# Batch-0 prologue reordered across the Tensor, Scalar, Vector and GpSimd engines, with the first score products started bank by bank

A Trainium2 kernel in raw Bass, reviewed for correctness before it was run.

## The reference

~~~python
import numpy as np
import jax
import jax.numpy as jnp
def _softmax(x, axis=-1):
    return jax.nn.softmax(x, axis=axis)
def _gelu(x):
    return jax.nn.gelu(x, approximate=True)
def _silu(x):
    return jax.nn.silu(x)
def _sigmoid(x):
    return jax.nn.sigmoid(x)
def _layernorm(x, axis=-1, eps=1e-05):
    m = jnp.mean(x, axis=axis, keepdims=True)
    v = jnp.var(x, axis=axis, keepdims=True)
    return (x - m) / jnp.sqrt(v + eps)
def _scatter_add(tgt, idx, src, axis=0):
    return tgt.at[idx].add(src)
def _segment_sum(src, seg, n):
    return jax.ops.segment_sum(src, seg, n)
kernel_name = 'mk_xattn_seq_d1_seqx_r2_b455df'
def setup_inputs(seed: int=0):
    np.random.seed(seed)
    _w = jnp.asarray
    def _rec_inputs():
        import jax
        import jax.numpy as jnp
        _rk = jax.random.key(seed)
        x = -0.0003929 + 0.9999 * jax.random.normal(jax.random.fold_in(_rk, 1), (16, 512, 512), jnp.float32)
        _lenS = 512 - jax.random.randint(jax.random.fold_in(_rk, 7), (16,), 0, max(1, 512 // 4) + 1, jnp.int32)
        _lenS2 = 512 - jax.random.randint(jax.random.fold_in(_rk, 8), (16,), 0, max(1, 512 // 4) + 1, jnp.int32)
        _ctx_768P = jax.random.normal(jax.random.fold_in(_rk, 11), (16, 16, 384), jnp.float32)
        _ctx_768c = jax.random.dirichlet(jax.random.fold_in(_rk, 511), 0.3 * jnp.ones((16,), jnp.float32), (16, 512))
        _ctx_768t = jnp.einsum('bsk,bkd->bsd', _ctx_768c, _ctx_768P)
        _ctx_768t = _ctx_768t * jax.lax.rsqrt(jnp.mean(jnp.square(_ctx_768t)) + 1e-12) * 0.953939
        ctx_768 = -5.15168e-05 + 0.999825 * (_ctx_768t + 0.3 * jax.random.normal(jax.random.fold_in(_rk, 611), (16, 512, 384), jnp.float32))
        return (x, ctx_768)
    x, ctx_768 = _rec_inputs()
    def _L0_xattn_setup():
        import jax, jax.numpy as jnp
        import numpy as np
        D_TEXT, D_AUDIO, D_HID = (512, 384, 512)
        EPS = 1e-05
        def layer_norm(x, gamma, beta):
            mu = jnp.mean(x, axis=-1, keepdims=True)
            var = jnp.mean(jnp.square(x - mu), axis=-1, keepdims=True)
            return (x - mu) * jax.lax.rsqrt(var + EPS) * gamma + beta
        key = jax.random.key(seed)
        ks = jax.random.split(key, 8)
        B, L, S = (16, 512, 1024)
        def xavier(k, shape):
            bound = np.sqrt(6.0 / (shape[0] + shape[1]))
            return jax.random.uniform(k, shape, jnp.float32, -bound, bound)
        return {'H_l': jax.random.normal(ks[0], (B, L, D_TEXT), jnp.float32), 'H_a': jax.random.normal(ks[1], (B, S, D_AUDIO), jnp.float32), 'W_text': xavier(ks[2], (D_TEXT, D_HID)), 'b_text': jnp.zeros((D_HID,), jnp.float32), 'W_audio': xavier(ks[3], (D_AUDIO, D_HID)), 'b_audio': jnp.zeros((D_HID,), jnp.float32), 'W_out': xavier(ks[4], (D_HID, D_HID)), 'b_out': jnp.zeros((D_HID,), jnp.float32), 'g1': jnp.ones((D_HID,), jnp.float32), 'beta1': jnp.zeros((D_HID,), jnp.float32), 'g2': jnp.ones((D_HID,), jnp.float32), 'beta2': jnp.zeros((D_HID,), jnp.float32), 'g_out': jnp.ones((D_HID,), jnp.float32), 'beta_out': jnp.zeros((D_HID,), jnp.float32)}
    _L0_xattn_all = _L0_xattn_setup()
    _L0_xattn_in = {k: v for k, v in _L0_xattn_all.items() if k in ('W_text', 'b_text', 'W_audio', 'b_audio', 'W_out', 'b_out', 'g1', 'beta1', 'g2', 'beta2', 'g_out', 'beta_out')}
    del _L0_xattn_all
    return {'x': x, 'ctx_768': ctx_768, 'L0_xattn_W_text': _L0_xattn_in['W_text'], 'L0_xattn_b_text': _L0_xattn_in['b_text'], 'L0_xattn_W_audio': _L0_xattn_in['W_audio'], 'L0_xattn_b_audio': _L0_xattn_in['b_audio'], 'L0_xattn_W_out': _L0_xattn_in['W_out'], 'L0_xattn_b_out': _L0_xattn_in['b_out'], 'L0_xattn_g1': _L0_xattn_in['g1'], 'L0_xattn_beta1': _L0_xattn_in['beta1'], 'L0_xattn_g2': _L0_xattn_in['g2'], 'L0_xattn_beta2': _L0_xattn_in['beta2'], 'L0_xattn_g_out': _L0_xattn_in['g_out'], 'L0_xattn_beta_out': _L0_xattn_in['beta_out']}
def reference(x, ctx_768, L0_xattn_W_text, L0_xattn_b_text, L0_xattn_W_audio, L0_xattn_b_audio, L0_xattn_W_out, L0_xattn_b_out, L0_xattn_g1, L0_xattn_beta1, L0_xattn_g2, L0_xattn_beta2, L0_xattn_g_out, L0_xattn_beta_out):
    import jax
    import jax.numpy as jnp
    def _L0_xattn_ref(H_l, H_a, W_text, b_text, W_audio, b_audio, W_out, b_out, g1, beta1, g2, beta2, g_out, beta_out):
        import jax, jax.numpy as jnp
        import numpy as np
        D_TEXT, D_AUDIO, D_HID = (512, 384, 512)
        EPS = 1e-05
        def layer_norm(x, gamma, beta):
            mu = jnp.mean(x, axis=-1, keepdims=True)
            var = jnp.mean(jnp.square(x - mu), axis=-1, keepdims=True)
            return (x - mu) * jax.lax.rsqrt(var + EPS) * gamma + beta
        text_p = jnp.einsum('bld,dh->blh', H_l, W_text) + b_text
        audio_p = jnp.einsum('bsd,dh->bsh', H_a, W_audio) + b_audio
        Q = layer_norm(text_p, g1, beta1)
        K = layer_norm(audio_p, g2, beta2)
        V = audio_p
        scale = 1.0 / np.sqrt(D_HID).astype(np.float32)
        scores = jnp.einsum('blh,bsh->bls', Q, K) * scale
        alpha = jax.nn.softmax(scores, axis=-1)
        H_hyper = jnp.einsum('bls,bsh->blh', alpha, V)
        H_hyper = jnp.einsum('blh,hk->blk', H_hyper, W_out) + b_out
        return layer_norm(H_hyper + H_l, g_out, beta_out)
    x = _L0_xattn_ref(x, ctx_768, L0_xattn_W_text, L0_xattn_b_text, L0_xattn_W_audio, L0_xattn_b_audio, L0_xattn_W_out, L0_xattn_b_out, L0_xattn_g1, L0_xattn_beta1, L0_xattn_g2, L0_xattn_beta2, L0_xattn_g_out, L0_xattn_beta_out)
    return x
_drawn_inputs = setup_inputs
def setup_inputs(seed=0):
    import zlib
    import numpy as np
    out = dict(_drawn_inputs(seed))
    spreads = {'L0_xattn_b_text': (0.0, 0.521),
     'L0_xattn_b_audio': (0.0, 0.1),
     'L0_xattn_b_out': (0.0, 0.1),
     'L0_xattn_g1': (1.0, 0.2),
     'L0_xattn_beta1': (0.0, 0.511),
     'L0_xattn_g2': (1.0, 0.2),
     'L0_xattn_beta2': (0.0, 0.8),
     'L0_xattn_g_out': (1.0, 0.2),
     'L0_xattn_beta_out': (0.0, 0.1)}
    factors = {}
    for name, (base, spread) in spreads.items():
        noise = np.random.default_rng([zlib.crc32(name.encode()), seed]).standard_normal(out[name].shape)
        drawn = base * np.exp(spread * noise) if base else spread * noise
        out[name] = jnp.asarray(drawn.astype(out[name].dtype))
    for name, factor in factors.items():
        out[name] = (out[name] * factor).astype(out[name].dtype)
    return out
~~~

## The kernel before

This version passed the check below.

Parts that the change does not touch are left out, as marked.

~~~python
import concourse.bass as bass
from concourse import mybir
from contextlib import ExitStack
def cross_attention(nc, x_rows, x_cols, ctx_rows, ctx_cols, w_text, b_text, b_text_col, w_audio, w_audio_t, b_audio, b_audio_col,
                    w_out, b_out, g1, beta1, g2, beta2, g_out, beta_out, out):
    f32 = mybir.dt.float32
    f32r = mybir.dt.float32r
    ALU = mybir.AluOpType
    ACT = mybir.ActivationFunctionType
    AX = mybir.AxisListType
    P = 128
    BATCHES, _, ROWS_H = x_rows.shape
    H = w_out.shape[1]
    D = w_audio.shape[0]
    T = ROWS_H // H
    L = T * P
    KH = H // P
    KD = D // P
    assert T == 4 and KH == 4 and L == 512
    SCALE = float(H) ** -0.5
    EPS = 1e-5
    DMA = 16
# ... lines 23 to 25 left out
    with ctx:
        def sb(name, shape, dt=f32):
            return ctx.enter_context(nc.sbuf_tensor(name, shape, dt))
        def sem(name):
            return ctx.enter_context(nc.semaphore(name))
# ... lines 31 to 42 left out
        MINUS_HALF, EPSILON, ZERO, ONE = range(4)
# ... lines 44 to 53 left out
        diag_hi, diag_lo = sb("diag_hi", [P, T, P], f32r), sb("diag_lo", [P, T, P], f32r)
        qT_hi, qT_lo = sb("qT_hi", [P, KH, L], f32r), sb("qT_lo", [P, KH, L], f32r)
        kT_hi, kT_lo = sb("kT_hi", [P, KH, L], f32r), sb("kT_lo", [P, KH, L], f32r)
        pT_hi, pT_lo = sb("pT_hi", [P, T, L], f32r), sb("pT_lo", [P, T, L], f32r)
        pcT_hi, pcT_lo = cT_hi, cT_lo
# ... lines 59 to 63 left out
        bank = [ctx.enter_context(nc.psum_tensor(f"bank{i}", [P, 512], f32)) for i in range(8)]
        A, B = bank[0:4], bank[4:8]
# ... lines 66 to 68 left out
        ba_row, bt_row = squares[:, 0, :], squares[:, 1, :]
        audio_squares0 = xT_in
        s_wt = [sem(f"wt_landed{c}") for c in range(KH)]
        s_wa = [sem(f"wa_landed{c}") for c in range(KD)]
# ... lines 73 to 85 left out
        s_wvmm, s_resmm = sem("wv_product"), sem("res_product")
        s_wvhi, s_wvlo, s_res = sem("wv_hi_made"), sem("wv_lo_made"), sem("res_row_made")
        s_xTin, s_cTin, s_cin = sem("xT_landed"), sem("cT_landed"), sem("c_landed")
        s_xin = [sem(f"x_tile{t}_landed") for t in range(T)]
# ... lines 90 to 93 left out
        class Side:
            def __init__(self, name, inT, in_hi, in_lo, w_hi, w_lo, chunks, raw, hi, lo, bias, g, beta):
# ... lines 96 to 111 left out
                self.spread = sem(name + "_rstd_spread")
                self.normed = sem(name + "_normed")
                self.affine = sem(name + "_affine")
                self.hi_made, self.lo_made = sem(name + "_hi"), sem(name + "_lo")
        audio = Side("audio", cT_in, cT_hi, cT_lo, wa_hi, wa_lo, KD, k_raw, kT_hi, kT_lo, 0, G2, BETA2)
        text = Side("text", xT_in, xT_hi, xT_lo, wt_hi, wt_lo, KH, q_raw, qT_hi, qT_lo, 1, G1, BETA1)
        s_smm, s_smax, s_sbias, s_exp = (
            sem("scores_product"), sem("scores_max"), sem("scores_bias"), sem("exp_made"))
        s_pinv = sem("p_inv_made")
# ... lines 121 to 130 left out
        def _(sp):
# ... lines 132 to 174 left out
            def last_stores(b):
                for t in (1, 2, 3, 0):
                    if t:
                        sp.wait_ge(s_yout_last, t)
                    else:
                        sp.wait_ge(s_yout, done(b, T, 0))
                    store(b, t)
# ... lines 182 to 186 left out
            for t in range(T):
                sp.wait_ge(s_stored[t], DMA * BATCHES)
        @block.tensor
        def _(pe):
            def product(psum, pairs, chunks, before_chunk=lambda k: None, after_chunk=lambda k: None):
                for k in range(chunks):
                    before_chunk(k)
                    for n, (l, r) in enumerate(pairs):
                        last = nc.tensor.matmul(psum, l(k), r(k), start=(k == 0 and n == 0),
                                                stop=(k == chunks - 1 and n == len(pairs) - 1))
                    if k < chunks - 1:
                        after_chunk(k)
                return last
            def halves(t, left_hi, left_lo, right_hi, right_lo):
                rows = slice(t * P, (t + 1) * P)
                lh, ll = (lambda k: left_hi[:, k, rows]), (lambda k: left_lo[:, k, rows])
                rh, rl = (lambda k: right_hi[:, k, :]), (lambda k: right_lo[:, k, :])
                return [(lh, rh), (lh, rl), (ll, rh)]
            def tile_product(t, left_hi, left_lo, right_hi, right_lo, chunks, psum, before_chunk=lambda k: None):
                return product(psum, halves(t, left_hi, left_lo, right_hi, right_lo), chunks, before_chunk)
            def project_as_cut(side, banks, in_hi_made, in_lo_made, w_hi_made, w_lo_made):
                for k in range(side.chunks):
                    for n in range(3):
                        if n == 0:
                            pe.wait_ge(in_hi_made, k + 1)
                            pe.wait_ge(w_hi_made, k + 1)
                        elif n == 1:
                            pe.wait_ge(in_lo_made, k + 1)
                            pe.wait_ge(w_lo_made, k + 1)
                        for c in range(KH):
                            l, r = halves(c, side.w_hi, side.w_lo, side.in_hi, side.in_lo)[n]
                            last = nc.tensor.matmul(banks[c][:, :], l(k), r(k), start=(k == 0 and n == 0),
                                                    stop=(k == side.chunks - 1 and n == 2))
                            if k == side.chunks - 1 and n == 2:
                                last.then_inc(side.product_made, 1)
            def project(side, c, after_chunk=lambda k: None):
                product(B[c][:, :], halves(c, side.w_hi, side.w_lo, side.in_hi, side.in_lo), side.chunks,
                        after_chunk=after_chunk).then_inc(side.product_made, 1)
            def project_audio(b, reused=True):
                pe.wait_ge(s_cTlo, done(b, KD, KD - 1))
                for c in range(KH):
                    if reused:
                        pe.wait_ge(s_y, done(b - 2, T, c))
                    elif c == 0:
                        pe.wait_ge(s_wvlo, KD)
                    project(audio, c)
            def project_text(b, c, after_chunk=lambda k: None):
                pe.wait_ge(s_xTlo, done(b, KH, KH - 1))
                pe.wait_ge(audio.biased, done(b, KH, c))
                project(text, c, after_chunk)
            def sum_partitions(side, b, bank, last_reader):
                pe.wait_ge(*last_reader)
                pe.wait_ge(side.fold_made, done(b, 2, 1))
                nc.tensor.matmul(bank[:, 0:L // 32], same_of_32[:, :], side.folded[:, :], start=True,
                                 stop=True).then_inc(side.summed, 1)
            def spread(side, b, bank):
                pe.wait_ge(side.diag_made, done(b, 2, 1))
                for diag in (diag_hi, diag_lo):
                    last = nc.tensor.matmul(bank[:, :], ones[:, :], diag[:, :, :].rearrange("p t i -> p (t i)"),
                                            start=(diag is diag_hi), stop=(diag is diag_lo))
                last.then_inc(side.spread, 1)
            def set_up_product(k, left, psum, ready):
                last = nc.tensor.matmul(psum, left, wo_in[:, k, :], start=(k == 0), stop=(k == KH - 1))
                if k == KH - 1:
                    last.then_inc(ready, 1)
            def first_scores():
                pe.wait_ge(s_res, 1)
                for k in range(KH):
                    pe.wait_ge(audio.lo_made, k + 1)
                    pe.wait_ge(text.lo_made, k + 1)
                    for t in range(T):
                        for n, (l, r) in enumerate(halves(t, qT_hi, qT_lo, kT_hi, kT_lo)):
                            last = nc.tensor.matmul(A[t][:, :], l(k), r(k), start=(k == 0 and n == 0),
                                                    stop=(k == KH - 1 and n == 2))
                        if k == KH - 1:
                            last.then_inc(s_smm, 1)
            def scores(b, after_tile=lambda t: None):
                pe.wait_ge(text.lo_made, done(b, KH, 0))
                def chunk(k):
                    pe.wait_ge(audio.lo_made, done(b, KH, k))
                    if k:
                        pe.wait_ge(text.lo_made, done(b, KH, k))
                for t in range(T):
                    tile_product(t, qT_hi, qT_lo, kT_hi, kT_lo, KH, A[t][:, :],
                                 chunk if t == 0 else lambda k: None).then_inc(s_smm, 1)
                    after_tile(t)
            def transpose_probs(b, t, j, bank):
                return nc.tensor.transpose(bank[:, t * P:(t + 1) * P], work[:, t, j * P:(j + 1) * P], ident[:, :])
            def probs_t(b):
                pe.wait_ge(s_exp, done(b, T, T - 1))
                for j in range(T):
                    for t in range(T):
                        last = transpose_probs(b, t, j, A[j])
                    last.then_inc(s_ptr, 1)
            def probs_t_of_tile(b, t):
                pe.wait_ge(s_y, done(b - 1, T, T - 1))
                pe.wait_ge(s_exp, done(b, T, t))
                for j in range(T):
                    last = transpose_probs(b, t, j, B[j])
                    if t == T - 1:
                        last.then_inc(s_ptr, 1)
            def probs_ctx(b, i, by_tile=False, after_chunk=lambda k: None):
                pe.wait_ge(s_clo, done(b, T, T - 1))
                def chunk(j):
                    if by_tile or j == 0:
                        pe.wait_ge(s_plo, done(b, T, j if by_tile else T - 1))
                d = slice(i * P, (i + 1) * P)
                ch, cl = (lambda j: c_hi[:, j, d]), (lambda j: c_lo[:, j, d])
                ph, pl = (lambda j: pT_hi[:, j, :]), (lambda j: pT_lo[:, j, :])
                product(A[i][:, :], [(ch, ph), (cl, ph), (ch, pl)], T, chunk, after_chunk).then_inc(s_pcmm, 1)
            def output(b, tiles, next1=True):
                def chunk(k):
                    pe.wait_ge(s_pclo, done(b, KD, k))
                for t in tiles:
                    if next1:
                        pe.wait_ge(text.biased, done(b + 1, KH, t))
                    else:
                        pe.wait_ge(s_plo, done(b, T, T - 1))
                    tile_product(t, pcT_hi, pcT_lo, wv_hi, wv_lo, KD, B[t][:, :],
                                 chunk if t == 0 else lambda k: None).then_inc(s_omm, 1)
            project_as_cut(text, B, s_xThi, s_xTlo, s_wthi, s_wtlo)
            project_as_cut(audio, A, s_cThi, s_cTlo, s_wahi, s_walo)
            pe.wait_ge(s_waT, DMA)
            pe.wait_ge(s_wo, DMA)
            for i in range(KD):
                pe.wait_ge(text.biased, i + 1)
                for k in range(KH):
                    set_up_product(k, waT_in[:, k, i * P:(i + 1) * P], B[i][:, :], s_wvmm)
                    if (i, k) == (0, 0):
                        sum_partitions(text, 0, B[3], (text.biased, KH))
                    elif (i, k) == (1, 0):
                        pe.wait_ge(s_ones, 1)
                        spread(text, 0, B[3])
                    elif (i, k) == (2, 0):
                        sum_partitions(audio, 0, A[3], (audio.biased, KH))
                    elif (i, k) == (2, 3):
                        spread(audio, 0, A[3])
            pe.wait_ge(s_bacols, 1)
# ... lines 325 to 327 left out
            def step(b, first=False):
                if first:
                    first_scores()
                else:
                    scores(b)
                project_audio(b + 1, reused=not first)
# ... lines 334 to 337 left out
                project_text(b + 1, 2)
                project_text(b + 1, 3, lambda k: k == 0 and spread(audio, b + 1, A[3]))
                probs_ctx(b, 0)
                probs_ctx(b, 1, after_chunk=lambda k: k == 2 and sum_partitions(
                    text, b + 1, A[3], (audio.normed, done(b + 1, KH, KH - 1))))
                probs_ctx(b, 2)
                spread(text, b + 1, A[3])
                output(b, range(T))
            def last_step(b):
                scores(b, lambda t: t > 1 and probs_t_of_tile(b, t - 2))
                probs_t_of_tile(b, T - 2)
                probs_t_of_tile(b, T - 1)
# ... lines 350 to 357 left out
        def _(act):
# ... lines 359 to 383 left out
            def square(side, b, chunks, squares=squares, first=False):
                if side is text and 0 in chunks and not first:
                    act.wait_ge(audio.fold_made, done(b, 2, 1))
                for c in chunks:
                    act.wait_ge(side.biased, done(b, KH, c))
                    nc.scalar.activation(squares[:, c, :], side.raw[:, c, :], ACT.Square).then_inc(side.squared, 1)
            def variance(side, b, bank):
                act.wait_ge(side.summed, done(b, 1, 0))
                for g in range(4):
                    group = slice(32 * g, 32 * g + 32)
                    nc.scalar.activation(side.var[group, :],
                                         bank[group, 0:L // 32].rearrange("p (t g) -> p g t", g=4)[:, g, :],
                                         ACT.Identity, scale=1.0 / H,
                                         bias=consts[group, EPSILON, 0:1]).then_inc(side.var_made, 1)
            def cut_rstd(side, b):
                act.wait_ge(side.rstd_made, done(b, 1, 0))
                nc.scalar.activation(side.rstd_hi[:, :], side.rstd[:, :], ACT.Copy).then_inc(side.rstd_hi_made, 1)
            def affine_chunk(side, b, c):
                act.wait_ge(side.normed, done(b, KH, c))
                nc.scalar.activation(side.raw[:, c, :], side.raw[:, c, :], ACT.Identity,
                                     scale=cols[:, side.g, c:c + 1],
                                     bias=cols[:, side.beta, c:c + 1]).then_inc(side.affine, 1)
            def cut_chunk(side, b, c):
                act.wait_ge(side.affine, done(b, KH, c))
                nc.scalar.activation(side.hi[:, c, :], side.raw[:, c, :], ACT.Copy).then_inc(side.hi_made, 1)
            def affine(side, b, chunks=range(KH + 1)):
                for c in chunks:
                    if c < KH:
                        affine_chunk(side, b, c)
                    if c:
                        cut_chunk(side, b, c - 1)
            def exps(b, tiles):
                for t in tiles:
# ... lines 417 to 425 left out
                act.wait_ge(s_pcmm, done(b, KD, i))
                nc.scalar.activation(pcT_hi[:, i, :], A[i][:, :], ACT.Copy).then_inc(s_pchi, 1)
            def norm_y(b, tiles=range(T), by_tile=False):
                for t in tiles:
                    if by_tile or t == 0:
                        act.wait_ge(s_ybias, done(b, 1, t))
                    nc.scalar.activation(y[:, t, :], y[:, t, :], ACT.Identity, scale=y_rstd[:, t:t + 1],
                                         bias=y_bias[:, t:t + 1]).then_inc(s_yn, 1)
            def first_audio_hi(c):
                first_hi(audio, c, wa_in, wa_hi, KH + 2, s_cT0, s_cThi, s_wahi)
            for c in range(KH):
                first_hi(text, c, wt_in, wt_hi, 0, s_xT0, s_xThi, s_wthi)
            first_audio_hi(0)
            act.wait_ge(s_wtlo, KH)
            act.wait_ge(s_bcent, 2)
            first_bias(text, 0, B)
            first_bias(text, 1, B)
            first_square(text, 0, squares)
            first_audio_hi(1)
            first_bias(text, 2, B)
            first_square(text, 1, squares)
            first_bias(text, 3, B)
            first_audio_hi(2)
            first_square(text, 2, squares)
            first_square(text, 3, squares)
            act.wait_ge(s_walo, KD)
            act.wait_ge(s_xTlo, KH)
            act.wait_ge(s_const, 4)
            first_bias(audio, 0, A)
            first_bias(audio, 1, A)
            variance(text, 0, B[3])
            first_square(audio, 0, audio_squares0)
            first_bias(audio, 2, A)
            cut_rstd(text, 0)
            first_square(audio, 1, audio_squares0)
            first_bias(audio, 3, A)
            first_square(audio, 2, audio_squares0)
            first_square(audio, 3, audio_squares0)
            affine_chunk(text, 0, 0)
            affine_chunk(text, 0, 1)
            cut_chunk(text, 0, 0)
            variance(audio, 0, A[3])
            affine_chunk(text, 0, 2)
            cut_rstd(audio, 0)
            cut_chunk(text, 0, 1)
            affine_chunk(text, 0, 3)
            cut_chunk(text, 0, 2)
            affine_chunk(audio, 0, 0)
            cut_chunk(audio, 0, 0)
            cut_chunk(text, 0, 3)
            for c in range(1, KH):
                affine_chunk(audio, 0, c)
                cut_chunk(audio, 0, c)
            for i in range(KD):
                act.wait_ge(s_wvmm, i + 1)
                nc.scalar.activation(wv_hi[:, i, :], B[i][:, :], ACT.Copy).then_inc(s_wvhi, 1)
            cut_xT(1, range(KH))
            def step(b, first=False, next1=True, next2=True):
                if next1:
                    if not first:
                        act.wait_ge(s_omm, done(b - 1, T, T - 1))
                    cut_cT(b + 1)
                if not next1:
                    cut_c(b)
                exps(b, (0,) if next1 else (0, 1))
                if not first:
                    norm_y(b - 1, (0, 1))
                exps(b, (1,) if next1 else (2,))
                if not first:
                    norm_y(b - 1, (2, 3))
                exps(b, (2, 3) if next1 else (3,))
                if not next1:
                    probs_hi(b, B)
                if next1:
                    cut_c(b)
                    square(audio, b + 1, range(KH))
                    probs_hi(b, A)
                    variance(audio, b + 1, A[3])
                    square(text, b + 1, (0,))
                    cut_rstd(audio, b + 1)
                    square(text, b + 1, (1, 2))
                    affine(audio, b + 1, (0, 1))
                    square(text, b + 1, (3,))
                    affine(audio, b + 1, (2, 3, 4))
                probs_ctx_hi(b, 0)
                if next1:
                    variance(text, b + 1, A[3])
                probs_ctx_hi(b, 1)
                if next1:
                    cut_rstd(text, b + 1)
                probs_ctx_hi(b, 2)
                if next1:
# ... lines 518 to 527 left out
        def _(dve):
# ... lines 529 to 567 left out
            def add_bias(side, b, chunks, banks=B):
                for c in chunks:
                    dve.wait_ge(side.product_made, done(b, KH, c))
                    nc.vector.tensor_scalar(side.raw[:, c, :], banks[c][:, :],
                                            bias_cols[:, side.bias, c:c + 1], None,
                                            ALU.add).then_inc(side.biased, 1)
            def add_audio_squares0():
                for c in range(1, KH):
                    dve.wait_ge(audio.squared, c + 1)
                    if c > 1:
                        dve.wait_ge(audio.added, c - 1)
                    nc.vector.tensor_tensor(audio_squares0[:, 0, :], audio_squares0[:, 0, :], audio_squares0[:, c, :],
                                            ALU.add).then_inc(audio.added, 1)
            def fold(side, b, squares=squares):
                u32 = mybir.dt.uint32
                dve.wait_ge(side.added, done(b, KH - 1, KH - 2))
                nc.vector.transpose(squares[:, 1, :].bitcast(u32), squares[:, 0, :].bitcast(u32)).then_inc(side.fold_made, 1)
                dve.wait_ge(side.fold_made, done(b, 2, 0))
                nc.vector.reduce_sum(side.folded[:, :], squares[:, 1, :].rearrange("p (n i) -> p n i", i=32),
                                     AX.X).then_inc(side.fold_made, 1)
            def diagonals(side, b):
                for diag, column, made in ((diag_hi, side.rstd, side.rstd_made), (diag_lo, side.rstd_lo, side.rstd_lo_made)):
                    dve.wait_ge(made, done(b, 1, 0))
                    nc.vector.tensor_tensor(diag[:, :, :],
                                            ident[:, :].rearrange("p (o i) -> p o i", o=1).broadcast_to([P, T, P]),
                                            column[:, :].rearrange("p (t o) -> p t o", o=1).broadcast_to([P, T, P]),
                                            ALU.mult).then_inc(side.diag_made, 1)
            def norm(side, b, c, bank=A[3]):
                if c == 0:
                    dve.wait_ge(side.spread, done(b, 1, 0))
                nc.vector.tensor_tensor(side.raw[:, c, :], side.raw[:, c, :], bank[:, :],
                                        ALU.mult).then_inc(side.normed, 1)
            def cut(side, b, c):
                dve.wait_ge(side.hi_made, done(b, KH, c))
                nc.vector.tensor_tensor(side.lo[:, c, :], side.raw[:, c, :], f(side.hi[:, c, :]),
                                        ALU.subtract).then_inc(side.lo_made, 1)
            def score_max(b, t):
                dve.wait_ge(s_smm, done(b, T, t))
                nc.vector.reduce_max(s_max[:, t:t + 1], A[t][:, :], AX.X).then_inc(s_smax, 1)
                dve.wait_ge(s_smax, done(b, T, t))
# ... lines 608 to 618 left out
                dve.wait_ge(s_pchi, done(b, KD, i))
                nc.vector.tensor_tensor(pcT_lo[:, i, :], A[i][:, :], f(pcT_hi[:, i, :]),
                                        ALU.subtract).then_inc(s_pclo, 1)
            def scale_and_shift(b, t):
                dve.wait_ge(s_yn, done(b, T, t))
                nc.vector.tensor_tensor(y[:, t, :], y[:, t, :], go_row[:, :], ALU.mult).then_inc(s_yg_last, 1)
                dve.wait_ge(s_yg_last, t)
                nc.vector.tensor_tensor(y[:, t, :], y[:, t, :], be_row[:, :], ALU.add).then_inc(s_yout_last, 1)
            def output_rows(b, t):
                if t == 0:
                    dve.wait_ge(s_pinv, done(b, 1, 0))
                dve.wait_ge(s_xres, done(b, T, t))
                dve.wait_ge(s_omm, done(b, T, t))
                nc.vector.scalar_tensor_tensor(out=y[:, t, :], in0=B[t][:, :], scalar=p_inv[:, t:t + 1],
                                               in1=y[:, t, :], op0=ALU.mult, op1=ALU.add).then_inc(s_y, 1)
                dve.wait_ge(s_y, done(b, T, t))
                nc.vector.bn_stats(y_bn[:, t, :], y[:, t, :]).then_inc(s_ybn, 1)
                dve.wait_ge(s_walo, 1)
                dve.wait_ge(s_ybn, done(b, T, t))
                nc.vector.bn_aggr(y_mv[:, t, :], y_bn[:, t, :]).then_inc(s_ymv, 1)
            dve.wait_ge(s_const, 4)
            nc.vector.tensor_copy(ones[:, :], consts[:, ONE, 0:1].broadcast_to([P, P])).then_inc(s_ones, 1)
            dve.wait_ge(s_const, 5)
            same = same_of_32[:, :].rearrange("p (g i) -> p g i", i=32)
            nc.vector.reduce_sum(same[:, 0, :], ident[:, :].rearrange("p (g i) -> p i g", i=32),
                                 AX.X).then_inc(s_same, 1)
            dve.wait_ge(s_same, 1)
            nc.vector.tensor_copy(same[:, 1:4, :], same[:, 0:1, :].broadcast_to([P, 3, 32])).then_inc(s_same, 1)
            dve.wait_ge(s_same, 2)
            first_lo(text, wt_in, 0, s_wt, s_xThi, s_xTlo, s_wthi, s_wtlo)
            dve.wait_ge(s_cols, 6 * DMA)
            centre_bias(text, bt_row, BT, KH)
            centre_bias(audio, ba_row, BA, KH + 1)
            nc.vector.tensor_copy(ba_cols, cols[:, BA, :].rearrange("p (c o) -> p c o", o=1)
                                  .broadcast_to([P, KH, P])).then_inc(s_bacols, 1)
            first_lo(audio, wa_in, KH + 2, s_wa, s_cThi, s_cTlo, s_wahi, s_walo)
            fold(text, 0)
            diagonals(text, 0)
            norm(text, 0, 0, B[3])
            norm(text, 0, 1, B[3])
            add_audio_squares0()
            fold(audio, 0, audio_squares0)
            norm(text, 0, 2, B[3])
            norm(text, 0, 3, B[3])
            diagonals(audio, 0)
            norm(audio, 0, 0)
            norm(audio, 0, 1)
            cut(audio, 0, 0)
            norm(audio, 0, 2)
            cut(audio, 0, 1)
            norm(audio, 0, 3)
            dve.wait_ge(s_rows, 3 * DMA)
            dve.wait_ge(s_resmm, 1)
            nc.vector.tensor_tensor(res_row[:, :], A[0][:, :], res_row[:, :], ALU.add).then_inc(s_res, 1)
            cut(audio, 0, 2)
            cut(audio, 0, 3)
            for i in range(KD):
                dve.wait_ge(s_wvhi, i + 1)
                nc.vector.tensor_tensor(wv_lo[:, i, :], B[i][:, :], f(wv_hi[:, i, :]),
                                        ALU.subtract).then_inc(s_wvlo, 1)
            cut_xT(1, range(KH))
            def step(b, first=False, next1=True):
                if first:
                    cut_cT(b + 1)
                score_max(b, 0)
                if next1 and not first:
                    cut_cT(b + 1)
                    cut_xT(b + 1, (0, 1))
                score_max(b, 1)
                if next1 and not first:
                    cut_xT(b + 1, (2, 3))
                elif not next1:
                    for t in range(T):
                        cut_c(b, t)
                score_max(b, 2)
                score_max(b, 3)
                inverse_sums(b)
                if next1:
                    for t in range(T):
                        add_bias(audio, b + 1, (t,))
                        cut_c(b, t)
                else:
                    probs_lo(b, B)
                if next1:
                    probs_lo(b, A)
                if next1:
                    add_bias(text, b + 1, (0,))
                    fold(audio, b + 1)
                    add_bias(text, b + 1, (1,))
                    diagonals(audio, b + 1)
                    add_bias(text, b + 1, (2,))
                    norm(audio, b + 1, 0)
                    norm(audio, b + 1, 1)
                    norm(audio, b + 1, 2)
                    add_bias(text, b + 1, (3,))
                    norm(audio, b + 1, 3)
                    cut(audio, b + 1, 0)
                    fold(text, b + 1)
                    for c in range(1, KH):
                        cut(audio, b + 1, c)
                probs_ctx_lo(b, 0)
                if next1:
                    diagonals(text, b + 1)
                probs_ctx_lo(b, 1)
                probs_ctx_lo(b, 2)
                if next1:
                    for c in range(KH):
                        norm(text, b + 1, c)
                    cut(text, b + 1, 0)
                    output_rows(b, 0)
                    cut(text, b + 1, 1)
                    cut(text, b + 1, 2)
                    output_rows(b, 1)
                    cut(text, b + 1, 3)
                    output_rows(b, 2)
                    output_rows(b, 3)
                else:
                    output_rows(b, 0)
                    for t in range(1, T):
# ... lines 738 to 745 left out
        def _(pool):
# ... lines 747 to 752 left out
            for row, v in ((ba_row, b_audio), (bt_row, b_text)):
                pool.dma_start(row, v.rearrange("(a h) -> a h", a=1).partition_broadcast(P)).then_inc(s_brows, DMA)
            for i, v in enumerate((g1, beta1, g2, beta2, b_audio_col, b_text_col)):
                pool.dma_start(cols[:, i, :], v).then_inc(s_cols, DMA)
            pool.dma_start(waT_in, w_audio_t.rearrange("(c p) d -> p c d", p=P)).then_inc(s_waT, DMA)
# ... lines 758 to 760 left out
            def add_squares(side, b):
                for c in range(1, KH):
# ... lines 763 to 765 left out
                    nc.gpsimd.tensor_tensor(squares[:, 0, :], squares[:, 0, :], squares[:, c, :],
                                            ALU.add).then_inc(side.added, 1)
            def inverse_deviation(side, b):
                pool.wait_ge(side.var_made, done(b, 4, 3))
                nc.gpsimd.tensor_tensor(side.rstd[:, :], side.var[:, :], consts[:, MINUS_HALF, :],
                                        ALU.pow).then_inc(side.rstd_made, 1)
                pool.wait_ge(side.rstd_hi_made, done(b, 1, 0))
                nc.gpsimd.tensor_tensor(side.rstd_lo[:, :], side.rstd[:, :], side.rstd_hi[:, :].bitcast(f32),
                                        ALU.subtract).then_inc(side.rstd_lo_made, 1)
            def add_residual(b):
                for t in range(T):
                    pool.wait_ge(s_xin[t], DMA * (b + 1))
                    nc.gpsimd.tensor_tensor(y[:, t, :], y[:, t, :], res_row[:, :], ALU.add).then_inc(s_xres, 1)
            def norms(b, n, t):
                nc.gpsimd.tensor_tensor(y_var[:, t], y_mv[:, t, 1], consts[:, EPSILON, t], ALU.add).then_inc(s_yvar, 1)
                pool.wait_ge(s_yvar, done(b, 1, n))
                nc.gpsimd.tensor_tensor(y_rstd[:, t], y_var[:, t], consts[:, MINUS_HALF, t],
                                        ALU.pow).then_inc(s_yrs, 1)
                pool.wait_ge(s_yrs, done(b, 1, n))
                nc.gpsimd.tensor_tensor(y_mr[:, t], y_mv[:, t, 0], y_rstd[:, t], ALU.mult).then_inc(s_ymr, 1)
                pool.wait_ge(s_ymr, done(b, 1, n))
                nc.gpsimd.tensor_tensor(y_bias[:, t], consts[:, ZERO, t], y_mr[:, t],
                                        ALU.subtract).then_inc(s_ybias, 1)
            def scale_and_shift(b, t):
                pool.wait_ge(s_yn, done(b, T, t))
                nc.gpsimd.tensor_tensor(y[:, t, :], y[:, t, :], go_row[:, :], ALU.mult).then_inc(s_yg, 1)
                pool.wait_ge(s_yg, done(b, T, t))
                nc.gpsimd.tensor_tensor(y[:, t, :], y[:, t, :], be_row[:, :], ALU.add).then_inc(s_yout, 1)
            def finish(b):
                pool.wait_ge(s_ymv, done(b, T, T - 1))
                norms(b, 0, slice(0, T))
                for t in range(T):
                    scale_and_shift(b, t)
            def finish_last(b):
                for t in range(T):
                    pool.wait_ge(s_ymv, done(b, T, t))
                    norms(b, t, slice(t, t + 1))
                scale_and_shift(b, 0)
            pool.wait_ge(s_const, 5)
            add_squares(text, 0)
            inverse_deviation(text, 0)
            for c in range(KH):
                if c == 1:
                    inverse_deviation(audio, 0)
                pool.wait_ge(text.hi_made, c + 1)
                nc.gpsimd.tensor_tensor(qT_lo[:, c, :], q_raw[:, c, :], qT_hi[:, c, :].bitcast(f32),
                                        ALU.subtract).then_inc(text.lo_made, 1)
            pool.wait_ge(s_res, 1)
            def step(b, first=False, next1=True):
                if not first:
                    finish(b - 1)
                if next1:
                    add_squares(audio, b + 1)
                    inverse_deviation(audio, b + 1)
                    add_squares(text, b + 1)
                    inverse_deviation(text, b + 1)
                add_residual(b)
            step(0, first=True)
            with pool.Fori(1, BATCHES - 1) as b:
                step(b)
            step(BATCHES - 1, next1=False)
            finish_last(BATCHES - 1)
def kernel(**inputs):
    import numpy as _np
    import concourse.bacc as _bacc
    from concourse import mybir as _mybir
    from concourse.bass_utils import run_bass_kernel_spmd as _run
    P = 128
    x = _np.asarray(inputs["x"])
    c = _np.asarray(inputs["ctx_768"])
    def rows(a):
        n, r, d = a.shape
        return a.reshape(n, P, (r // P) * d)
    def columns(a):
        n, r, d = a.shape
        return a.reshape(n, P, r // P, d // P, P).transpose(0, 4, 3, 2, 1).reshape(n, P, (d // P) * r)
    def column(v):
        return v.reshape(-1, P).T
    w = {k.removeprefix("L0_xattn_"): _np.asarray(v) for k, v in inputs.items()}
    given = {
        "x_rows": rows(x), "x_cols": columns(x), "ctx_rows": rows(c), "ctx_cols": columns(c),
        "w_text": w["W_text"], "b_text": w["b_text"], "w_audio": w["W_audio"], "w_audio_t": w["W_audio"].T,
# ... lines 848 to 854 left out
    for name, a in given.items():
        a = _np.ascontiguousarray(a)
        arrays[f"in_{name}"] = a
        aps[name] = nc.dram_tensor(f"in_{name}", a.shape, _mybir.dt.from_np(a.dtype), kind="ExternalInput").ap()
    n, r, d = x.shape
    aps["out"] = nc.dram_tensor("out_rows", (n, P, (r // P) * d), _mybir.dt.float32, kind="ExternalOutput").ap()
# ... lines 861 to 864 left out
~~~

## The change

The change shortens the path from the batch-0 projections to the first scores. The audio layer-norm statistics (fold, variance, reciprocal deviation) move ahead of the text normalisation, and the audio and text affine and cut steps are interleaved in the order the score chunks need them. `first_scores` no longer waits for the residual row before its first matmul. It starts banks A[1] and A[2] at once, takes A[0] after `s_res`, and starts A[3] in chunk 1 once the audio normalisation has finished reading that bank.

~~~diff
--- before.py
+++ after.py
@@ -249,18 +249,24 @@
                 last = nc.tensor.matmul(psum, left, wo_in[:, k, :], start=(k == 0), stop=(k == KH - 1))
                 if k == KH - 1:
                     last.then_inc(ready, 1)
             def first_scores():
-                pe.wait_ge(s_res, 1)
+                def tile(t, k):
+                    for n, (l, r) in enumerate(halves(t, qT_hi, qT_lo, kT_hi, kT_lo)):
+                        last = nc.tensor.matmul(A[t][:, :], l(k), r(k), start=(k == 0 and n == 0),
+                                                stop=(k == KH - 1 and n == 2))
+                    if k == KH - 1:
+                        last.then_inc(s_smm, 1)
                 for k in range(KH):
                     pe.wait_ge(audio.lo_made, k + 1)
                     pe.wait_ge(text.lo_made, k + 1)
-                    for t in range(T):
-                        for n, (l, r) in enumerate(halves(t, qT_hi, qT_lo, kT_hi, kT_lo)):
-                            last = nc.tensor.matmul(A[t][:, :], l(k), r(k), start=(k == 0 and n == 0),
-                                                    stop=(k == KH - 1 and n == 2))
-                        if k == KH - 1:
-                            last.then_inc(s_smm, 1)
+                    for t in (1, 2, 0) if k == 0 else range(T):
+                        if (k, t) == (0, 0):
+                            pe.wait_ge(s_res, 1)
+                        elif (k, t) == (1, T - 1):
+                            pe.wait_ge(audio.normed, KH)
+                            tile(t, 0)
+                        tile(t, k)
             def scores(b, after_tile=lambda t: None):
                 pe.wait_ge(text.lo_made, done(b, KH, 0))
                 def chunk(k):
                     pe.wait_ge(audio.lo_made, done(b, KH, k))
@@ -460,23 +466,26 @@
             first_square(audio, 1, audio_squares0)
             first_bias(audio, 3, A)
             first_square(audio, 2, audio_squares0)
             first_square(audio, 3, audio_squares0)
+            variance(audio, 0, A[3])
             affine_chunk(text, 0, 0)
             affine_chunk(text, 0, 1)
+            cut_rstd(audio, 0)
             cut_chunk(text, 0, 0)
-            variance(audio, 0, A[3])
+            cut_chunk(text, 0, 1)
             affine_chunk(text, 0, 2)
-            cut_rstd(audio, 0)
-            cut_chunk(text, 0, 1)
-            affine_chunk(text, 0, 3)
-            cut_chunk(text, 0, 2)
             affine_chunk(audio, 0, 0)
             cut_chunk(audio, 0, 0)
+            affine_chunk(audio, 0, 1)
+            cut_chunk(audio, 0, 1)
+            cut_chunk(text, 0, 2)
+            affine_chunk(audio, 0, 2)
+            cut_chunk(audio, 0, 2)
+            affine_chunk(text, 0, 3)
             cut_chunk(text, 0, 3)
-            for c in range(1, KH):
-                affine_chunk(audio, 0, c)
-                cut_chunk(audio, 0, c)
+            affine_chunk(audio, 0, 3)
+            cut_chunk(audio, 0, 3)
             for i in range(KD):
                 act.wait_ge(s_wvmm, i + 1)
                 nc.scalar.activation(wv_hi[:, i, :], B[i][:, :], ACT.Copy).then_inc(s_wvhi, 1)
             cut_xT(1, range(KH))
@@ -653,24 +662,24 @@
                                   .broadcast_to([P, KH, P])).then_inc(s_bacols, 1)
             first_lo(audio, wa_in, KH + 2, s_wa, s_cThi, s_cTlo, s_wahi, s_walo)
             fold(text, 0)
             diagonals(text, 0)
+            add_audio_squares0()
+            fold(audio, 0, audio_squares0)
             norm(text, 0, 0, B[3])
             norm(text, 0, 1, B[3])
-            add_audio_squares0()
-            fold(audio, 0, audio_squares0)
             norm(text, 0, 2, B[3])
+            diagonals(audio, 0)
             norm(text, 0, 3, B[3])
-            diagonals(audio, 0)
             norm(audio, 0, 0)
             norm(audio, 0, 1)
             cut(audio, 0, 0)
             norm(audio, 0, 2)
-            cut(audio, 0, 1)
-            norm(audio, 0, 3)
             dve.wait_ge(s_rows, 3 * DMA)
             dve.wait_ge(s_resmm, 1)
             nc.vector.tensor_tensor(res_row[:, :], A[0][:, :], res_row[:, :], ALU.add).then_inc(s_res, 1)
+            cut(audio, 0, 1)
+            norm(audio, 0, 3)
             cut(audio, 0, 2)
             cut(audio, 0, 3)
             for i in range(KD):
                 dve.wait_ge(s_wvhi, i + 1)
@@ -803,11 +812,10 @@
                 scale_and_shift(b, 0)
             pool.wait_ge(s_const, 5)
             add_squares(text, 0)
             inverse_deviation(text, 0)
+            inverse_deviation(audio, 0)
             for c in range(KH):
-                if c == 1:
-                    inverse_deviation(audio, 0)
                 pool.wait_ge(text.hi_made, c + 1)
                 nc.gpsimd.tensor_tensor(qT_lo[:, c, :], q_raw[:, c, :], qT_hi[:, c, :].bitcast(f32),
                                         ALU.subtract).then_inc(text.lo_made, 1)
             pool.wait_ge(s_res, 1)
~~~

## The check

The check is the build for the chip, then a run in the instruction-level simulator with its race detector on. The run must end, and the outputs must be finite and agree with the reference within bounds. The ways it can end:

A. it passes
B. a data race: two accesses to the same memory (SBUF, PSUM or DRAM) that nothing orders, a PSUM bank conflict among them
C. a semaphore race: a wait that different increments can meet, or an increment or clear that is not ordered with a wait and can change what the wait sees
D. deadlock or hang: instructions wait on each other for ever, whether the build finds the cycle, the simulator stops, or the run times out
E. NaN or inf turns up in an output or on the way
F. wrong values: finite, but they differ from the reference by more than the check allows
G. a read of memory that was never written or still holds another tile's data, or an access out of bounds
H. the build refuses the kernel: no space, an operand or instruction that the hardware rules do not allow, or a check of the builder such as low-precision accumulation
I. the chip stops the program with an error

## The review, before the run

The greatest risk is PSUM reuse in `first_scores`. The old single wait `pe.wait_ge(s_res, 1)` covered two banks. It covered A[0], because the residual add reads it, and A[3], because that add came after `norm(audio, 0, 3)` in Vector order. The add now comes before `norm(audio, 0, 3)`, so `s_res` no longer protects A[3].

- **A[3]:** read by `norm(audio, 0, c)`, four increments of `audio.normed`. Its first score write is `tile(3, 0)`, placed after `pe.wait_ge(audio.normed, KH)`, which is 4. No batch-1 increment can arrive earlier. Safe.
- **A[0]:** written by the residual product, read by the add that raises `s_res`. `tile(0, 0)` follows the wait at `(k, t) == (0, 0)`. Safe.
- **A[1], A[2]:** written before `s_res`. Their last readers are the Scalar engine's `first_bias(audio, 1..2, A)`. PE already waited for `(audio.biased, KH)` in `sum_partitions(audio, ...)`. Safe.
- **Concurrent accesses:** while Vector reads A[0] or A[3], PE writes only other banks. The Trainium skill's PSUM page makes a collision a matter of the same bank and quadrant, so this is clean.

**Accumulation.** A[3] runs k = 0, 1 back to back, then 2, 3. `start` is set only at k = 0, n = 0, and each group has its own bank. Every tile gets 4 × 3 matmuls. At k = 3 the order is 0..3, so `s_smm` gains four increments in the order `score_max` expects. Each tile keeps its summation order.

**Operands.** `tile(3, 0)` runs after `lo_made` reached 2 on both sides, so chunk 0 is ready.

**Shared diagonals.** `diag_hi` and `diag_lo` serve both sides. `diagonals(audio, 0)` now precedes `norm(text, 0, 3)`, but it still follows `norm(text, 0, 0)`, which waits for `text.spread`. PE has therefore finished reading the text diagonals.

**Audio squares.** `audio_squares0` is `xT_in`. `add_audio_squares0` waits for `audio.squared` and `audio.added`, and `fold` waits for 3 additions. Both only move earlier on Vector, so a later reload guarded by the fold or anything after it remains guarded. Even if `folded` were shared, `diagonals(text, 0)` follows the PE read through `summed`, `var_made` and `rstd_made`.

**B[3].** The text norms finish before `wv_lo`, and PE's next write to B[3] comes after `s_wvlo >= 3`.

**Deadlock, engine by engine.**
- Scalar `variance(audio)` needs `audio.summed`. PE gets there after `spread(text)`, which needs `diagonals(text)` and hence `cut_rstd(text, 0)`, already issued. The four audio squares are also earlier on Scalar.
- Scalar `cut_rstd(audio, 0)` follows affine text 0 and 1. These need only text norms 0 and 1, which precede `diagonals(audio)` on Vector.
- GpSimd `inverse_deviation(audio, 0)` needs `audio.var_made` = 4 and `rstd_hi_made`. Neither depends on `text.lo_made`, so moving it ahead of the text low cuts closes no cycle.
- Vector `cut(audio, 0, 0)` needs `audio.hi_made` = 1. Scalar reaches that with text norm 2 and audio norm 0 done.
- Vector then waits for `s_resmm`. PE issues that product before `first_scores`.
- Scalar affine audio 3 needs `audio.normed` = 4. Vector reaches it after the residual add and `cut(audio, 0, 1)`, whose `hi_made` = 2 is already on its way.
- PE's waits for `s_res`, `lo_made` 2 and `normed` 4 follow Vector's order.

**Counts.** Each side's affine and cut calls still run chunks 0..3 in order, so every `c + 1` threshold names the right chunk. GpSimd leaves the `s_res` wait earlier, but `add_squares` has its own batch-1 dependence and `add_residual` reads only the finished `res_row` and `y`. Shapes, dtypes and loop bodies do not change.

The place that deserves the least trust is the A[3] handover, together with the omitted loads behind `s_rows`. If those loads depended on a late audio norm, the moved wait could close a cycle, though nothing shown suggests it.

Chances: A 92%, B 3%, C 1%, D 2%, E 0.3%, F 0.7%, G 0.4%, H 0.4%, I 0.2%.

Forecast: A.

## The result

The version passed the check.

## An earlier try

An earlier version of this change deadlocked:

~~~text
DeadlockException: Deadlock detected!
simulate(): machine quiescent with 50 timeline(s) still parked — deadlock:
  core 0 I-1223: parked on SemWait { wait: SyncWait { sync_type: semaphore, id: 156, ant_name: Some("audio_rstd_made"), wait_mode: sem_ge_imm, wait_value: Some(1), wait_reg: None }, receive_overhead_ns: 8 }
  core 0 I-1225: parked on DeviceAcquire { device: Engine { engine: Activation, component: WAIT_STAGE }, role: OTHER, parts: DeviceParts { mask: 65535, mode: 0 } }
  core 0 I-1227: parked on DeviceAcquire { device: Engine { engine: Activation, component: WAIT_STAGE }, role: OTHER, parts: DeviceParts { mask: 65535, mode: 0 } }
  core 0 I-1229: parked on DeviceAcquire { device: Engine { engine: Activation, component: WAIT_STAGE }, role: OTHER, parts: DeviceParts { mask: 65535, mode: 0 } }
  core 0 I-1231: parked on DeviceAcquire { device: Engine { engine: Activation, component: WAIT_STAGE }, role: OTHER, parts: DeviceParts { mask: 65535, mode: 0 } }
  core 0 I-1233: parked on DeviceAcquire { device: Engine { engine: Activation, component: WAIT_STAGE }, role: OTHER, parts: DeviceParts { mask: 65535, mode: 0 } }
[cut]
~~~

From that version to this one:

~~~diff
--- before.py
+++ after.py
@@ -244,29 +244,34 @@
                 for diag in (diag_hi, diag_lo):
                     last = nc.tensor.matmul(bank[:, :], ones[:, :], diag[:, :, :].rearrange("p t i -> p (t i)"),
                                             start=(diag is diag_hi), stop=(diag is diag_lo))
                 last.then_inc(side.spread, 1)
             def set_up_product(k, left, psum, ready):
                 last = nc.tensor.matmul(psum, left, wo_in[:, k, :], start=(k == 0), stop=(k == KH - 1))
                 if k == KH - 1:
                     last.then_inc(ready, 1)
             def first_scores():
+                def tile(t, k):
+                    for n, (l, r) in enumerate(halves(t, qT_hi, qT_lo, kT_hi, kT_lo)):
+                        last = nc.tensor.matmul(A[t][:, :], l(k), r(k), start=(k == 0 and n == 0),
+                                                stop=(k == KH - 1 and n == 2))
+                    if k == KH - 1:
+                        last.then_inc(s_smm, 1)
                 for k in range(KH):
                     pe.wait_ge(audio.lo_made, k + 1)
                     pe.wait_ge(text.lo_made, k + 1)
-                    for t in (1, 2, 3, 0) if k == 0 else range(T):
-                        if k == t == 0:
+                    for t in (1, 2, 0) if k == 0 else range(T):
+                        if (k, t) == (0, 0):
                             pe.wait_ge(s_res, 1)
-                        for n, (l, r) in enumerate(halves(t, qT_hi, qT_lo, kT_hi, kT_lo)):
-                            last = nc.tensor.matmul(A[t][:, :], l(k), r(k), start=(k == 0 and n == 0),
-                                                    stop=(k == KH - 1 and n == 2))
-                        if k == KH - 1:
-                            last.then_inc(s_smm, 1)
+                        elif (k, t) == (1, T - 1):
+                            pe.wait_ge(audio.normed, KH)
+                            tile(t, 0)
+                        tile(t, k)
             def scores(b, after_tile=lambda t: None):
                 pe.wait_ge(text.lo_made, done(b, KH, 0))
                 def chunk(k):
                     pe.wait_ge(audio.lo_made, done(b, KH, k))
                     if k:
                         pe.wait_ge(text.lo_made, done(b, KH, k))
                 for t in range(T):
                     tile_product(t, qT_hi, qT_lo, kT_hi, kT_lo, KH, A[t][:, :],
                                  chunk if t == 0 else lambda k: None).then_inc(s_smm, 1)
@@ -802,21 +807,20 @@
                     scale_and_shift(b, t)
             def finish_last(b):
                 for t in range(T):
                     pool.wait_ge(s_ymv, done(b, T, t))
                     norms(b, t, slice(t, t + 1))
                 scale_and_shift(b, 0)
             pool.wait_ge(s_const, 5)
             add_squares(text, 0)
             inverse_deviation(text, 0)
+            inverse_deviation(audio, 0)
             for c in range(KH):
-                if c == 1:
-                    inverse_deviation(audio, 0)
                 pool.wait_ge(text.hi_made, c + 1)
                 nc.gpsimd.tensor_tensor(qT_lo[:, c, :], q_raw[:, c, :], qT_hi[:, c, :].bitcast(f32),
                                         ALU.subtract).then_inc(text.lo_made, 1)
             pool.wait_ge(s_res, 1)
             def step(b, first=False, next1=True):
                 if not first:
                     finish(b - 1)
                 if next1:
                     add_squares(audio, b + 1)
~~~

## Which parts matter

Each of these was run through the same check:

- the change without its part at lines 257 to 262 (from `for t in range(T):`) of the kernel before: failed with a data race ("PsumBankConflict: PSUM bank conflict (core 0): DVE READ(bank0) and the earlier PE WRITE(bank0) both use PSUM bank 0, partitions 0-31, and nothing orders them: the earlier instruction is PE instruction #109 and engine DVE is only synchronized with PE instructions through #106. Two engines may not access one 2048-byte PSUM bank within the same 32-partition quadrant at the same time, reads included and whether or not their bytes overlap (here partitions 0-127 on PE and 0-127 on DVE): the bank is one single-ported RAM per partition and the hardware does not ")
- the change without its part at lines 464 to 478 (from `affine_chunk(text, 0, 0)`) of the kernel before: passed the check

## Why

The riskiest place is the reuse of A[0] and A[3] by `first_scores`. Before the change, one `pe.wait_ge(s_res, 1)` covered both. The residual add on Vector reads A[0], and it came after `norm(audio, 0, 3)`, the last reader of A[3]. Now the add comes before that norm, so `s_res` no longer covers the last read of A[3], and A[3] needs another guard.

**A[0].** The guard is `if (k, t) == (0, 0): pe.wait_ge(s_res, 1)`, directly before the first write. One run decides its worth. Without the new loop part, the old early wait is already gone and the new one is missing. The check then reported "DVE READ(bank0) and the earlier PE WRITE(bank0)". The residual add is the Vector read of A[0] that fits.

**A[3].** At k = 0 the loop is `(1, 2, 0)`. A[3] is first written at (1, 3), after `pe.wait_ge(audio.normed, KH)`, a count of 4. That count is reached only when all four audio norms have read A[3]. `audio.lo_made` alone would not do: its value 1 comes from `cut(audio, 0, 0)`, and its value 2 from `cut(audio, 0, 1)`. Both precede `norm(audio, 0, 3)` on Vector.

The earlier try had `(1, 2, 3, 0)` at k = 0 and no such wait, so by the code PE could write A[3] while norms 2 and 3 still read it. That try stopped on a deadlock first, so this fault alone was not run.

**A[1] and A[2].** These are written without waiting for `s_res`. PE had already passed `(audio.biased, KH)` in `sum_partitions(audio, 0, A[3], ...)`, so the audio bias reads were done.

**GpSimd against Scalar.** The earlier try kept `if c == 1: inverse_deviation(audio, 0)` inside the text loop.
- GpSimd order: the wait `text.hi_made` for c = 0 comes first, and the audio `rstd_made` later.
- Scalar order: `cut_rstd(audio, 0)`, which waits for `audio.rstd_made`, comes first. `cut_chunk(text, 0, 0)`, which first raises `text.hi_made`, comes later.

So Scalar waited for GpSimd and GpSimd waited for Scalar. The tool's parked wait on "audio_rstd_made" at 1 matches, with Scalar instructions queued behind it. Calling `inverse_deviation(audio, 0)` before the loop removes the edge. The other difference, in `first_scores`, lies downstream of this wait and could not have caused it.

**Vector against Scalar.** `diagonals(audio, 0)` needs `rstd_lo_made`. That needs `cut_rstd(audio, 0)`, which on Scalar stands behind `affine_chunk(text, 0, 1)` and so behind text norm 1. Vector issues text norms 0, 1 and 2 first. Moving the diagonals above norm 1 would close a cycle (not run).

With the old Scalar order kept and everything else changed, the check passed. The Scalar reordering is therefore not needed for correctness. In the old order `affine_chunk(text, 0, 2)` stands before `cut_rstd(audio, 0)`, and norm 2 before the diagonals satisfies it.

**Numbers.** Each score bank still receives chunks 0 to 3 in order, with `start` only at its first matmul. `s_smm` still rises for tiles 0 to 3 in order at k = 3.

The evidence does not settle whether the change saves time. It also includes no run in which the `audio.normed` wait alone is removed.

## On a chip

The pass shows the ordering under the simulator's race model, and no chip run is shown. By the Trainium skill's PSUM page, a missed order between two engines on one bank and quadrant can, where their accesses coincide, raise an error notification on the chip, let the run finish, and leave wrong data; the waits on `s_res` and `audio.normed` are what the code offers against that. Nothing shown measures the time on a chip.

## The review in hindsight

The forecast was right. The deciding step was splitting the old wait by bank: "so `s_res` no longer protects A[3]", followed by finding `pe.wait_ge(audio.normed, KH)` in front of `tile(3, 0)`. The run without the new loop part confirms that the A[0] guard carries weight.

One point in the deadlock walk was right but incomplete. The review wrote of `inverse_deviation(audio, 0)`: "Neither depends on `text.lo_made`, so moving it ahead of the text low cuts closes no cycle". That is true, but the blocking edge in that loop is `pool.wait_ge(text.hi_made, c + 1)`. With the new Scalar order the move is required rather than merely harmless: `cut_rstd(audio, 0)` now precedes `cut_chunk(text, 0, 0)`. The earlier try shows the hang when the call stays at c = 1.

## What to carry to other kernels

When a change moves an instruction that raises a semaphore, list every buffer that the old wait on it covered through program order, and find the guard that each has now. Here the residual add moved above a norm, and A[3] needed its own wait.

When one engine's steps are reordered, write the order of waits and increments on each partner engine beside it. A call left at c = 1 on GpSimd deadlocked against a moved step on Scalar.
